# A change to a kernel

A Trainium2 kernel in Tile for eight cores. Each change is traced through the code before it is run; then its result is given, and at the end why.

## The inputs

From the reference program:

~~~python
kernel_name = 'mk_conv_seq_d1_conv_nchw256_4e88a3'
~~~

The reference program's inputs, by name, type and shape, before any split over the cores:

~~~text
x: bfloat16 [32, 256, 80, 80]
L0_conv_w1: bfloat16 [128, 256]
L0_conv_bn1_g: bfloat16 [128]
L0_conv_bn1_b: bfloat16 [128]
L0_conv_bn1_m: bfloat16 [128]
L0_conv_bn1_v: bfloat16 [128]
L0_conv_router_w: bfloat16 [4, 128]
L0_conv_router_b: bfloat16 [4]
L0_conv_ew: bfloat16 [4, 128, 128, 3, 3]
L0_conv_ebn_g: bfloat16 [4, 128]
L0_conv_ebn_b: bfloat16 [4, 128]
L0_conv_ebn_m: bfloat16 [4, 128]
L0_conv_ebn_v: bfloat16 [4, 128]
L0_conv_w3: bfloat16 [256, 128]
L0_conv_bn3_g: bfloat16 [256]
L0_conv_bn3_b: bfloat16 [256]
L0_conv_bn3_m: bfloat16 [256]
L0_conv_bn3_v: bfloat16 [256]
~~~

## The kernel

This version passes the check below.

~~~python
from concourse import bass, mybir
from concourse.libnrt import PhysicalAddress, get_dma_mask_from_physical, logical_to_physical_core_id
from concourse.masks import make_identity
BF = mybir.dt.bfloat16
F32 = mybir.dt.float32
ALU = mybir.AluOpType
ACTF = mybir.ActivationFunctionType
AX = mybir.AxisListType
NB = 4
T = 800
H2 = 400
TT = 100
NT = T // TT
NX = 8
ND = 6
UNITS = 33
AL = 2
E = 4
EPS = 0.001
P0 = "L0_conv_"
def input_shard_spec():
    return {}
def _pa(logical):
    return PhysicalAddress.from_phys(logical_to_physical_core_id(logical, 0))
def kernel(tc, ins, outs):
    nc = tc.nc
    out = outs[0]
    POOL = mybir.EngineType.Pool
    pid = nc.partition_id()
    is0 = pid == 0
    not0 = pid != 0
    oo = out[:].rearrange("b (h c) y x -> b c h (y x)", h=2)
    xx = ins["x"][:].rearrange("b (h c) y x -> b c h (y x)", h=2)
    with (
        tc.sbuf_pool(name="const", bufs=1) as cp,
        tc.sbuf_pool(name="slots", bufs=1) as sp,
        tc.sbuf_pool(name="xin", bufs=3) as xp,
        tc.sbuf_pool(name="work", bufs=2) as wp,
        tc.sbuf_pool(name="yes", bufs=5) as yp,
        tc.sbuf_pool(name="fin", bufs=3) as fp,
        tc.sbuf_pool(name="route", bufs=2) as rp,
        tc.psum_pool(name="mm", bufs=4) as pp,
    ):
        x0 = [sp.tile([128, 2 * H2], BF, name=f"x0{i}") for i in range(2)]
        xring = [sp.tile([128, 2 * T], BF, name=f"xr{i}") for i in range(NX)]
        slots = [sp.tile([128, 8, 2 * T], BF, name=f"slot{i}") for i in range(NB)]
        ident = cp.tile([128, 128], BF, name="ident")
        xgs, xis, parts, wds, yes, prs, pos, sos, fins = {}, {}, {}, {}, {}, {}, {}, {}, {}
        def place(u, r):
            return (0, r * T + u * H2, H2) if u < 2 else (u - 1, r * T, T)
        def ntok(u):
            return H2 if u < 2 else T
        def xtile(u):
            return x0[u][:] if u < 2 else xring[u % NX][:]
        def hv(ap, n):
            return ap[:, :2 * n].rearrange("p (h t) -> p h t", h=2)
        def jv(ap, n):
            return ap[:, :n].rearrange("p (j t) -> p j t", t=H2)
        def conv(u):
            n = ntok(u)
            nj = n // H2
            xt = hv(xtile(u), n)
            ps = pp.tile([128, 2, 512], F32, name="ps", tag="mm")
            for k in range(2):
                for j in range(nj):
                    nc.tensor.matmul(ps[:, j, :H2], lhsT=w1T[:, k, :], rhs=xt[:, k, j * H2:(j + 1) * H2], start=(k == 0), stop=(k == 1))
            xis[u] = xi = fp.tile([128, T], BF, name="xi")
            nc.scalar.activation(out=jv(xi, n), in_=ps[:, :nj, :H2], func=ACTF.Silu, scale=sc[:, 0:1], bias=sh[:, 0:1])
        def route_l(u):
            xi = xis[u]
            nt = ntok(u) // TT
            pl = pp.tile([128, NT, E], F32, name="pl", tag="mm")
            for t in range(nt):
                nc.tensor.matmul(pl[:TT, t, :], lhsT=xi[:, t * TT:(t + 1) * TT], rhs=rwT[:], start=True, stop=True)
            def small(name, *shape):
                return rp.tile([128, NT, *shape], F32, name=name)[:TT, :nt]
            L = small("L", E)
            nc.vector.tensor_tensor(out=L, in0=pl[:TT, :nt], in1=rbt[:TT, :nt], op=ALU.add)
            parts[u] = L, small("rank", E), small("mask", E), small("ml", E), rp.tile([128, NT], F32, name="s2")[:TT, :nt], small("d", E), small("gt", E, E), small("eq", E, E)
        def route_steps(u):
            L, rank, mask, ml, s2, d, gt, eq = parts[u]
            nt = ntok(u) // TT
            v = nc.vector
            lj = L.unsqueeze(2).to_broadcast([TT, nt, E, E])
            le = L.unsqueeze(3).to_broadcast([TT, nt, E, E])
            return [
                lambda: v.tensor_tensor(out=eq, in0=lj, in1=le, op=ALU.is_equal),
                lambda: v.tensor_tensor(out=gt, in0=lj, in1=le, op=ALU.is_gt),
                lambda: v.tensor_tensor(out=eq, in0=eq, in1=tri[:TT, :nt], op=ALU.mult),
                lambda: v.tensor_tensor(out=gt, in0=gt, in1=eq, op=ALU.add),
                lambda: v.tensor_reduce(out=rank, in_=gt, axis=AX.X, op=ALU.add),
                lambda: v.tensor_scalar(out=mask, in0=rank, scalar1=1.5, scalar2=None, op0=ALU.is_lt),
                lambda: v.tensor_tensor(out=ml, in0=mask, in1=L, op=ALU.mult),
                lambda: v.tensor_reduce(out=s2, in_=ml, axis=AX.X, op=ALU.add),
                lambda: v.scalar_tensor_tensor(out=d, in0=s2.unsqueeze(2).to_broadcast([TT, nt, E]), scalar=-0.5, in1=L, op0=ALU.mult, op1=ALU.add),
            ]
        def run(steps):
            for f in steps:
                f()
        def route_r(u):
            run(route_steps(u)[:5])
        def route_m(u):
            run(route_steps(u)[5:])
        def route_t(u):
            L, rank, mask, ml, s2, d, gt, eq = parts[u]
            nt = ntok(u) // TT
            nc.scalar.activation(out=d, in_=d, func=ACTF.Tanh)
            wds[u] = wd = rp.tile([128, NT, E], BF, name="wd")
            nc.vector.scalar_tensor_tensor(out=wd[:TT, :nt], in0=d, scalar=1.0, in1=mask, op0=ALU.add, op1=ALU.mult)
        def expert(u, e):
            xi, n = xis[u], ntok(u)
            nj = n // H2
            pe_ = pp.tile([128, 2, 512], F32, name="pe_", tag="mm")
            for j in range(nj):
                nc.tensor.matmul(pe_[:, j, :H2], lhsT=ewT[:, e, :], rhs=xi[:, j * H2:(j + 1) * H2], start=True, stop=True)
            yes[u, e] = ye = yp.tile([128, T], BF, name="ye")
            nc.scalar.activation(out=jv(ye, n), in_=pe_[:, :nj, :H2], func=ACTF.Silu, scale=sc[:, 1 + e:2 + e], bias=sh[:, 1 + e:2 + e])
        def weigh(u, e):
            if e == 0:
                prs[u] = wp.tile([128, E, T], BF, name="pr")
            wd, ye, pr, n = wds[u], yes[u, e], prs[u], ntok(u)
            pb = pp.tile([128, 2, 512], F32, name="pb", tag="mm")
            for t in range(n // TT):
                j, q = divmod(t, NT // 2)
                nc.tensor.matmul(pb[:, j, q * TT:(q + 1) * TT], lhsT=wd[:TT, t, e:e + 1].to_broadcast([TT, 128]), rhs=ident[:TT, :TT], start=True, stop=True)
            nc.vector.tensor_tensor(out=jv(pr[:, e, :], n), in0=pb[:, :n // H2, :H2], in1=jv(ye, n), op=ALU.mult)
        def proj(u, e):
            pr = prs[u]
            for h in range(2):
                if e == 0:
                    pos[u, h] = pp.tile([128, 2, 512], F32, name="po", tag="mm")
                for j in range(ntok(u) // H2):
                    nc.tensor.matmul(pos[u, h][:, j, :H2], lhsT=w3T[:, h, :], rhs=pr[:, e, j * H2:(j + 1) * H2], start=(e == 0), stop=(e == E - 1))
        def last_act(u):
            n = ntok(u)
            for h in range(2):
                sos[u, h] = so = wp.tile([128, T], BF, name="so")
                nc.scalar.activation(out=jv(so, n), in_=pos[u, h][:, :n // H2, :H2], func=ACTF.Silu, scale=sc[:, 5 + h:6 + h], bias=sh[:, 5 + h:6 + h])
        def add_steps(u):
            n = ntok(u)
            fins[u] = fp.tile([128, 2 * T], BF, name="fin")
            fin, xt = hv(fins[u], n), hv(xtile(u), n)
            return [
                lambda: nc.vector.tensor_tensor(out=fin[:, 0, :], in0=sos[u, 0][:, :n], in1=xt[:, 0, :], op=ALU.add),
                lambda: nc.vector.tensor_tensor(out=fin[:, 1, :], in0=sos[u, 1][:, :n], in1=xt[:, 1, :], op=ALU.add),
            ]
        def last_add(u):
            run(add_steps(u))
        def xsrc(u, r):
            b, c, n = place(u, r)
            return xx[b][:, :, c:c + n]
        def senders(u):
            h = 1 + (u + NX - NB) % 7
            order = [2, 4, 6, 1, 5, 3, 7]
            return order if u < 2 else [q for q in order if q != h] + [h]
        def send(u):
            s = u % NB
            n = ntok(u)
            slot, fin = slots[s], fins[u]
            helped = range(ND, UNITS)
            lx, sx = u + 6, u + NX - NB
            if lx in helped:
                xgs[lx] = xp.tile([128, 2 * T], BF, name="xg")
            for arm in tc.SwitchCoreId([POOL], n=128):
                r = arm.logical % 8
                base = arm.logical - r
                me = int(arm)
                if r == 0:
                    if NB <= u + AL < UNITS:
                        z = (u + AL) % NB
                        done = u + AL - NB
                        free = 0xFFFF
                        peers = []
                        for q in (4, 5, 6, 7, 1, 2, 3):
                            to = _pa(base + q)
                            bit = 1 << ((get_dma_mask_from_physical(me, to.phys) & free).bit_length() - 1)
                            free &= ~bit
                            peers.append((to, bit))
                        to, bit = peers[0]
                        cc.remote_sem_update(ack[z], pid=to.pnc, routing_id=to.rid, dma_engine_mask=bit, release=[slots[z][:]] + ([xtile(done)] if done >= 2 else []))
                        cc.remote_dma_fused([
                            bass.RemoteDMATransfer(dma_engine_mask=bit, srcs=[], dsts=[bass.Dst(None, rid=to.rid, pnc=to.pnc, write_sem=ack[z].sem)])
                            for to, bit in peers[1:]
                        ])
                    total = {q: bin(get_dma_mask_from_physical(_pa(base + q).phys, me)).count("1") for q in range(1, 8)}
                    for q in senders(u):
                        cc.wait_inc(recv[s * 7 + q - 1], total[q], acquire=[slot[:, q:q + 1, :2 * n]])
                    if sx in helped:
                        cc.wait_inc(xrecv[sx % NX], total[1 + sx % 7], acquire=[xtile(sx)])
                else:
                    to = _pa(base)
                    mask = get_dma_mask_from_physical(me, to.phys)
                    if u >= NB:
                        cc.wait_inc(ack[s], 1, block_collective=True)
                    cc.remote_dma(slot[:, r, :2 * n], fin[:, :2 * n], remote_sem=recv[s * 7 + r - 1], pid=to.pnc, routing_id=to.rid, dma_engine_mask=mask)
                    if sx in helped and r == 1 + sx % 7:
                        cc.remote_dma(xtile(sx), xgs[sx][:], remote_sem=xrecv[sx % NX], pid=to.pnc, routing_id=to.rid, dma_engine_mask=mask)
                    if lx in helped:
                        nc.gpsimd.dma_start(out=hv(xtile(lx), T), in_=xsrc(lx, r))
                        if r == 1 + lx % 7:
                            nc.gpsimd.dma_start(out=hv(xgs[lx], T), in_=xsrc(lx, 0))
            for r in [0] + senders(u):
                b, c, n = place(u, r)
                src = hv(fin[:] if r == 0 else slot[:, r], n)
                nc.sync.dma_start(out=oo[b][:, :, c:c + n], in_=src, cond=is0)
        vec1 = cp.tile([4, 128], BF, name="vec1")
        for i, n in ((2, "bn1_m"), (1, "bn1_b")):
            nc.gpsimd.dma_start(out=vec1[i:i + 1, :], in_=ins[P0 + n][:].unsqueeze(0))
        with tc.collective(replica_groups=[list(range(8))], shared_outs=[s[:] for s in slots] + [x[:] for x in xring], sems=8 * NB + NX) as cc:
            recv, ack, xrecv = cc.sems[:7 * NB], cc.sems[7 * NB:8 * NB], cc.sems[8 * NB:]
            def load(u):
                b, c, n = place(u, 0)
                nc.sync.dma_start(out=hv(xtile(u), n), in_=xx[b][:, :, bass.ds(pid * T + c, n)])
            w1r = cp.tile([128, 256], BF, name="w1r")
            vece = cp.tile([16, 128], BF, name="vece")
            vec3 = cp.tile([8, 128], BF, name="vec3")
            rwr = cp.tile([4, 128], BF, name="rwr")
            rbb = cp.tile([128, E], BF, name="rbb")
            ewr = cp.tile([128, E, 1152], BF, name="ewr")
            w3r = cp.tile([128, 2, 128], BF, name="w3r")
            w1T = cp.tile([128, 2, 128], BF, name="w1T")
            rwT = cp.tile([128, E], BF, name="rwT")
            ewT = cp.tile([128, E, 128], BF, name="ewT")
            w3T = cp.tile([128, 2, 128], BF, name="w3T")
            vt = cp.tile([128, 28], F32, name="vt")
            sc = cp.tile([128, 7], F32, name="sc")
            sh = cp.tile([128, 7], F32, name="sh")
            var = cp.tile([128, 7], F32, name="var")
            half = cp.tile([128, 7], F32, name="half")
            rbt = cp.tile([128, NT, E], F32, name="rbt")
            tri = cp.tile([128, NT, E, E], F32, name="tri")
            warm = cp.tile([128, 1], F32, name="warm")
            def tr(dst, src, n, m, act=False):
                ps = pp.tile([128, 128], BF, name="tps", tag="mm")
                nc.tensor.transpose(ps[:m, :n], src, ident[:n, :n])
                if act:
                    nc.scalar.copy(dst, ps[:m, :n])
                else:
                    nc.vector.tensor_copy(dst, ps[:m, :n])
            def tr2(dst, src):
                ps = pp.tile([128, 2, 128], BF, name="tps2", tag="mm")
                for i in range(2):
                    nc.tensor.transpose(ps[:, i, :], src[i], ident[:])
                nc.scalar.copy(dst, ps[:])
            def tr_ew(e):
                tr2(ewT[:, e:e + 2, :], [ewr[:, e + i, :].rearrange("o (c k) -> o c k", k=9)[:, :, 4] for i in range(2)])
            def scales_a(o, n, base):
                s = slice(o, o + n)
                nc.vector.tensor_scalar(out=var[:, s], in0=vt[:, base + 3 * n:base + 4 * n], scalar1=EPS, scalar2=None, op0=ALU.add)
                nc.gpsimd.tensor_tensor(out=var[:, s], in0=var[:, s], in1=half[:, s], op=ALU.pow)
            def scale_steps(o, n, base):
                s = slice(o, o + n)
                v = nc.vector
                return [
                    lambda: v.tensor_tensor(out=sc[:, s], in0=var[:, s], in1=vt[:, base:base + n], op=ALU.mult),
                    lambda: v.tensor_tensor(out=sh[:, s], in0=sc[:, s], in1=vt[:, base + 2 * n:base + 3 * n], op=ALU.mult),
                    lambda: v.tensor_tensor(out=sh[:, s], in0=vt[:, base + n:base + 2 * n], in1=sh[:, s], op=ALU.subtract),
                ]
            def spin(k):
                ps = pp.tile([128, 128], F32, name="spin", tag="mm")
                for _ in range(k):
                    nc.tensor.matmul(ps[:], lhsT=ident[:], rhs=ident[:], start=True, stop=True)
            ew = ins[P0 + "ew"][:]
            def load_ew(e):
                nc.sync.dma_start(out=ewr[:, e], in_=ew[e].rearrange("o c a b -> o (c a b)"))
            with tc.manual_schedule():
                load(0)
                for i, n in ((3, "bn1_v"), (0, "bn1_g")):
                    nc.scalar.dma_start(out=vec1[i:i + 1, :], in_=ins[P0 + n][:].unsqueeze(0))
                nc.scalar.dma_start(out=w1r[:], in_=ins[P0 + "w1"][:])
                nc.scalar.dma_start(out=ewr[:, 0], in_=ew[0].rearrange("o c a b -> o (c a b)"))
                make_identity(nc, ident[:])
                nc.gpsimd.dma_start(out=rwr[:], in_=ins[P0 + "router_w"][:])
                load_ew(1)
                for eng, i, n in ((nc.sync, 3, "ebn_v"), (nc.sync, 0, "ebn_g"), (nc.gpsimd, 2, "ebn_m"), (nc.gpsimd, 1, "ebn_b")):
                    eng.dma_start(out=vece[4 * i:4 * i + 4, :], in_=ins[P0 + n][:])
                nc.vector.memset(warm[:], 0.0)
                nc.scalar.activation(out=warm[:], in_=warm[:], func=ACTF.Silu)
                nc.sync.dma_start(out=rbb[:], in_=ins[P0 + "router_b"][:].unsqueeze(0).to_broadcast([128, E]))
                load_ew(2)
                load_ew(3)
                load(1)
                for i, n in enumerate(("bn3_g", "bn3_b", "bn3_m", "bn3_v")):
                    nc.sync.dma_start(out=vec3[2 * i:2 * i + 2, :], in_=ins[P0 + n][:].rearrange("(h c) -> h c", h=2))
                nc.sync.dma_start(out=w3r[:], in_=ins[P0 + "w3"][:].rearrange("(h o) c -> o h c", h=2))
                for u in range(2, ND):
                    load(u)
                nc.vector.memset(half[:], -0.5)
                nc.vector.memset(tri[:], 0.0)
                for e in range(1, E):
                    nc.vector.memset(tri[:, :, e, 0:e], 1.0)
                spin(14)
                tr(vt[:, 0:4], vec1[:], 4, 128)
                scales_a(0, 1, 0)
                tr2(w1T[:], [w1r[:, k * 128:(k + 1) * 128] for k in range(2)])
                run(scale_steps(0, 1, 0))
                conv(0)
                tr(rwT[:], rwr[:], 4, 128)
                nc.vector.tensor_copy(rbt[:], rbb[:].unsqueeze(1).to_broadcast([128, NT, E]))
                tr(vt[:, 4:20], vece[:], 16, 128)
                scales_a(1, 4, 4)
                spin(4)
                route_l(0)
                a, b = route_steps(0), scale_steps(1, 4, 4)
                run([a[0], a[1], a[2], b[0], a[3], b[1], a[4], b[2], a[5], a[6], a[7], a[8]])
                tr_ew(0)
                expert(0, 0)
                route_t(0)
                spin(4)
                expert(0, 1)
                tr_ew(2)
                weigh(0, 0)
                expert(0, 2)
                tr(vt[:, 20:28], vec3[:], 8, 128)
                weigh(0, 1)
                scales_a(5, 2, 20)
                tr2(w3T[:], [w3r[:, h, :] for h in range(2)])
                expert(0, 3)
                weigh(0, 2)
                run(scale_steps(5, 2, 20))
                nc.vector.tensor_scalar(out=sc[:, 5:7], in0=sc[:, 5:7], scalar1=0.5, scalar2=None, op0=ALU.mult)
                weigh(0, 3)
                conv(1)
                for e in range(E):
                    proj(0, e)
                last_act(0)
                route_l(1)
                a, b = route_steps(1), add_steps(0)
                run(a[:5] + [b[0], a[5], b[1]])
                for arm in tc.SwitchCoreId([POOL], n=128):
                    if arm.logical % 8 == 0:
                        cc.wait_entry_barrier(synchronizes=[k[:] for k in slots])
                send(0)
                run(a[6:])
                expert(1, 0)
                route_t(1)
                expert(1, 1)
                weigh(1, 0)
                expert(1, 2)
                weigh(1, 1)
                expert(1, 3)
                weigh(1, 2)
                conv(2)
                proj(1, 0)
                weigh(1, 3)
                for e in range(1, E):
                    proj(1, e)
                last_act(1)
                route_l(2)
                a, b = route_steps(2), add_steps(1)
                run(a[:5] + [b[0], a[5], b[1]])
                send(1)
                run(a[6:])
                expert(2, 0)
                route_t(2)
                expert(2, 1)
                weigh(2, 0)
                expert(2, 2)
                weigh(2, 1)
                expert(2, 3)
                weigh(2, 2)
                conv(3)
                proj(2, 0)
                weigh(2, 3)
                for e in range(1, E):
                    proj(2, e)
                last_act(2)
                route_l(3)
                a, b = route_steps(3), add_steps(2)
                run(a[:5] + [b[0], a[5], b[1]])
                send(2)
                run(a[6:])
                expert(3, 0)
                route_t(3)
                conv(4)
            with tc.manual_schedule(engines={mybir.EngineType.PE, mybir.EngineType.Activation, mybir.EngineType.DVE}):
                for u in range(3, UNITS):
                    more = u + 1 < UNITS
                    weigh(u, 0)
                    if u > 3:
                        last_add(u - 1)
                        send(u - 1)
                    expert(u, 1)
                    if more:
                        route_l(u + 1)
                    weigh(u, 1)
                    expert(u, 2)
                    weigh(u, 2)
                    if more:
                        route_r(u + 1)
                    expert(u, 3)
                    if u + 2 < UNITS:
                        conv(u + 2)
                    proj(u, 0)
                    weigh(u, 3)
                    if more:
                        expert(u + 1, 0)
                    for e in range(1, E):
                        proj(u, e)
                    if more:
                        route_m(u + 1)
                        route_t(u + 1)
                    last_act(u)
                last_add(UNITS - 1)
                send(UNITS - 1)
~~~

## The check

Each version is built for the chip and then run in the instruction-level simulator with its race detector on. The run must end, and the outputs must be finite and agree with the reference within bounds. A version can fail by a data race, a semaphore race, a deadlock, NaN or inf, wrong values, a read of memory that it has not written, or a refusal by the build. The simulator fills memory that was never written with NaN and refuses most reads of bytes that still belong to an earlier tile. Tile gives a tile its slot at its first write; tiles of one tag take their slots in the order in which the code first writes them, while other ready work may be reordered; a deadlock over slots is found when the kernel is built.

## Change 1, to the kernel above

~~~diff
--- before.py
+++ after.py
@@ -203,15 +203,14 @@
                 b, c, n = place(u, r)
                 src = hv(fin[:] if r == 0 else slot[:, r], n)
                 nc.sync.dma_start(out=oo[b][:, :, c:c + n], in_=src, cond=is0)
-        vec1 = cp.tile([4, 128], BF, name="vec1")
-        for i, n in ((2, "bn1_m"), (1, "bn1_b")):
-            nc.gpsimd.dma_start(out=vec1[i:i + 1, :], in_=ins[P0 + n][:].unsqueeze(0))
         with tc.collective(replica_groups=[list(range(8))], shared_outs=[s[:] for s in slots] + [x[:] for x in xring], sems=8 * NB + NX) as cc:
             recv, ack, xrecv = cc.sems[:7 * NB], cc.sems[7 * NB:8 * NB], cc.sems[8 * NB:]
             def load(u):
                 b, c, n = place(u, 0)
                 nc.sync.dma_start(out=hv(xtile(u), n), in_=xx[b][:, :, bass.ds(pid * T + c, n)])
             w1r = cp.tile([128, 256], BF, name="w1r")
+            vec1v = cp.tile([1, 128], BF, name="vec1v")
+            vec1 = cp.tile([3, 128], BF, name="vec1")
             vece = cp.tile([16, 128], BF, name="vece")
             vec3 = cp.tile([8, 128], BF, name="vec3")
             rwr = cp.tile([4, 128], BF, name="rwr")
@@ -237,13 +236,16 @@
                     nc.scalar.copy(dst, ps[:m, :n])
                 else:
                     nc.vector.tensor_copy(dst, ps[:m, :n])
-            def tr2(dst, src):
+            def tr2(dst, src, act=True):
                 ps = pp.tile([128, 2, 128], BF, name="tps2", tag="mm")
                 for i in range(2):
                     nc.tensor.transpose(ps[:, i, :], src[i], ident[:])
-                nc.scalar.copy(dst, ps[:])
+                if act:
+                    nc.scalar.copy(dst, ps[:])
+                else:
+                    nc.vector.tensor_copy(dst, ps[:])
             def tr_ew(e):
-                tr2(ewT[:, e:e + 2, :], [ewr[:, e + i, :].rearrange("o (c k) -> o c k", k=9)[:, :, 4] for i in range(2)])
+                tr(ewT[:, e, :], ewr[:, e, :].rearrange("o (c k) -> o c k", k=9)[:, :, 4], 128, 128, act=True)
             def scales_a(o, n, base):
                 s = slice(o, o + n)
                 nc.vector.tensor_scalar(out=var[:, s], in0=vt[:, base + 3 * n:base + 4 * n], scalar1=EPS, scalar2=None, op0=ALU.add)
@@ -264,22 +266,25 @@
             def load_ew(e):
                 nc.sync.dma_start(out=ewr[:, e], in_=ew[e].rearrange("o c a b -> o (c a b)"))
             with tc.manual_schedule():
+                row = lambda n: ins[P0 + n][:].unsqueeze(0)
+                nc.scalar.dma_start(out=vec1v[:], in_=row("bn1_v"))
+                nc.scalar.dma_start(out=w1r[:], in_=ins[P0 + "w1"][:])
+                nc.scalar.dma_start(out=vec1[0:1, :], in_=row("bn1_g"))
                 load(0)
-                for i, n in ((3, "bn1_v"), (0, "bn1_g")):
-                    nc.scalar.dma_start(out=vec1[i:i + 1, :], in_=ins[P0 + n][:].unsqueeze(0))
-                nc.scalar.dma_start(out=w1r[:], in_=ins[P0 + "w1"][:])
-                nc.scalar.dma_start(out=ewr[:, 0], in_=ew[0].rearrange("o c a b -> o (c a b)"))
+                nc.scalar.dma_start(out=vec1[2:3, :], in_=row("bn1_m"))
+                nc.scalar.dma_start(out=vec1[1:2, :], in_=row("bn1_b"))
                 make_identity(nc, ident[:])
                 nc.gpsimd.dma_start(out=rwr[:], in_=ins[P0 + "router_w"][:])
-                load_ew(1)
+                load(1)
                 for eng, i, n in ((nc.sync, 3, "ebn_v"), (nc.sync, 0, "ebn_g"), (nc.gpsimd, 2, "ebn_m"), (nc.gpsimd, 1, "ebn_b")):
                     eng.dma_start(out=vece[4 * i:4 * i + 4, :], in_=ins[P0 + n][:])
                 nc.vector.memset(warm[:], 0.0)
                 nc.scalar.activation(out=warm[:], in_=warm[:], func=ACTF.Silu)
+                load_ew(0)
+                load_ew(1)
                 nc.sync.dma_start(out=rbb[:], in_=ins[P0 + "router_b"][:].unsqueeze(0).to_broadcast([128, E]))
                 load_ew(2)
                 load_ew(3)
-                load(1)
                 for i, n in enumerate(("bn3_g", "bn3_b", "bn3_m", "bn3_v")):
                     nc.sync.dma_start(out=vec3[2 * i:2 * i + 2, :], in_=ins[P0 + n][:].rearrange("(h c) -> h c", h=2))
                 nc.sync.dma_start(out=w3r[:], in_=ins[P0 + "w3"][:].rearrange("(h o) c -> o h c", h=2))
@@ -289,53 +294,62 @@
                 nc.vector.memset(tri[:], 0.0)
                 for e in range(1, E):
                     nc.vector.memset(tri[:, :, e, 0:e], 1.0)
-                spin(14)
-                tr(vt[:, 0:4], vec1[:], 4, 128)
+                spin(6)
+                tr(vt[:, 3:4], vec1v[:], 1, 128)
                 scales_a(0, 1, 0)
                 tr2(w1T[:], [w1r[:, k * 128:(k + 1) * 128] for k in range(2)])
+                spin(6)
+                tr(vt[:, 0:3], vec1[:], 3, 128)
                 run(scale_steps(0, 1, 0))
                 conv(0)
                 tr(rwT[:], rwr[:], 4, 128)
                 nc.vector.tensor_copy(rbt[:], rbb[:].unsqueeze(1).to_broadcast([128, NT, E]))
                 tr(vt[:, 4:20], vece[:], 16, 128)
                 scales_a(1, 4, 4)
-                spin(4)
+                conv(1)
+                spin(2)
                 route_l(0)
-                a, b = route_steps(0), scale_steps(1, 4, 4)
-                run([a[0], a[1], a[2], b[0], a[3], b[1], a[4], b[2], a[5], a[6], a[7], a[8]])
+                a = route_steps(0)
+                run(a[:3])
+                route_l(1)
+                b = scale_steps(1, 4, 4)
                 tr_ew(0)
                 expert(0, 0)
+                c = route_steps(1)
+                run([b[0], a[3], b[1], a[4], b[2], a[5], c[0], a[6], c[1], a[7], c[2], a[8], c[3]])
+                tr_ew(1)
                 route_t(0)
-                spin(4)
+                run(c[4:6])
+                spin(2)
                 expert(0, 1)
+                weigh(0, 0)
+                run(c[6:])
                 tr_ew(2)
-                weigh(0, 0)
+                expert(1, 0)
+                route_t(1)
+                weigh(0, 1)
                 expert(0, 2)
                 tr(vt[:, 20:28], vec3[:], 8, 128)
-                weigh(0, 1)
                 scales_a(5, 2, 20)
-                tr2(w3T[:], [w3r[:, h, :] for h in range(2)])
+                tr_ew(3)
+                weigh(0, 2)
                 expert(0, 3)
-                weigh(0, 2)
+                tr2(w3T[:], [w3r[:, h, :] for h in range(2)], act=False)
                 run(scale_steps(5, 2, 20))
                 nc.vector.tensor_scalar(out=sc[:, 5:7], in0=sc[:, 5:7], scalar1=0.5, scalar2=None, op0=ALU.mult)
-                weigh(0, 3)
-                conv(1)
-                for e in range(E):
+                for e in range(3):
+                    if e == 1:
+                        weigh(0, 3)
                     proj(0, e)
+                expert(1, 1)
+                weigh(1, 0)
+                proj(0, 3)
                 last_act(0)
-                route_l(1)
-                a, b = route_steps(1), add_steps(0)
-                run(a[:5] + [b[0], a[5], b[1]])
+                last_add(0)
                 for arm in tc.SwitchCoreId([POOL], n=128):
                     if arm.logical % 8 == 0:
                         cc.wait_entry_barrier(synchronizes=[k[:] for k in slots])
                 send(0)
-                run(a[6:])
-                expert(1, 0)
-                route_t(1)
-                expert(1, 1)
-                weigh(1, 0)
                 expert(1, 2)
                 weigh(1, 1)
                 expert(1, 3)
~~~

### Trace

1. The diff, hunk by hunk.
 - Hunk 1: drops `vec1 = [4, 128]` and its two Pool DMAs; adds `vec1v` [1,128] and `vec1` [3,128] in `cp`.
 - Hunk 2: `tr2` gains `act`; `tr_ew(e)` now transposes one expert through `tr` into `ewT[:, e, :]` (tag "mm").
 - Hunk 3: reorders preamble DMAs: bn1 rows and `w1r` on ACT, `load(1)` earlier, `ewr[:, 0]` moved to SP.
 - Hunk 4: splits the bn1 transpose (vt column 3, then 0:3), changes the spins, moves `conv(1)`, `route_l(1)` and the routing of unit 1 forward, regroups `scale_steps(1, 4, 4)`, interleaves experts and weighs of units 0 and 1, moves `proj` and `last_add(0)`. It touches tags mm, ye, xi, pr, wd, L and their fellows, and `sc`, `sh`, `vt`, `ewT`.

2. bn1 rows. `vec1v` gets bn1_v; `vec1` rows 0, 1, 2 get bn1_g, bn1_b, bn1_m. `tr(vt[:, 3:4], vec1v[:], 1, 128)` gives column 3, and `tr(vt[:, 0:3], vec1[:], 3, 128)` gives columns 0 to 2. `scales_a(0, 1, 0)` reads `vt[:, 3:4]`, the variance. `scale_steps(0, 1, 0)` reads 0:1 (g), 2:3 (m) and 1:2 (b), and it runs after the second transpose. Odd counts of 2-byte elements: the Trainium skill's PSUM page says a transpose with an odd count zeroes the half-word after the last element. That is column 1 or column 3 of `ps`, which the copy of `ps[:m, :n]` never reads. All four columns are written before their readers.

3. Expert weights. `tr_ew(0)`, `(1)`, `(2)`, `(3)` are all called. Uses: expert(0,0) follows tr_ew(0); expert(0,1) follows tr_ew(1); expert(0,2) follows tr_ew(2); expert(0,3) follows tr_ew(3). expert(1,0) needs only column 0, and expert(1,1) needs column 1. `load_ew(0)` fills `ewr[:, 0]` before the transposes in the text. The strided source was already read with the same view by `tr2`, and the output fits [128,128] BF in a bank. No gap in `ewT`.

4. Routing order for units 0 and 1. Unit 0 runs a[0..2], then a[3], a[4], a[5], a[6], a[7], a[8]: nine steps in order. Unit 1 runs c[0], c[1], c[2], c[3], then `c[4:6]`, then `c[6:]`: also nine. `route_t(0)` follows a[8]; `route_t(1)` follows c[8]. Two units live at once in `rp` with bufs=2 fit, and L(2) comes after both units' early steps. wd(0) and wd(1) occupy two slots; wd(2) comes after weigh(0,3). The routing is complete.

5. Slots. xi: units 0, 1, then 2 at `conv(2)`; three slots, and `conv(3)` follows the last read of xi(0) in expert(0,3). ye in write order: 00, 01, 10, 02, 03, 11. The sixth needs a free slot of five, and ye00 is released by weigh(0,0) earlier. pr: unit 0 and unit 1 at weigh(1,0), two slots; pr(2) comes after proj(0,3).
 PSUM: each "mm" slot is 2 × 512 × 4 = 4096 bytes, two banks, four slots in the eight banks. From `proj(0, 0)` to `last_act(0)` two slots are held by `po`. In between, pb(0,3), pe_(1,1) and pb(1,0) are first written. Could three tiles in the two remaining slots make a cycle? pb(0,3) is released by the DVE product of weigh(0,3), whose inputs come from before it, so pb(1,0) can take that slot from the free pool. No wait there depends on `proj(0, 3)`. The cycle does not form if slots come from the free pool.

6. Scales for the experts: who writes `sc[:, 1:5]` and `sh[:, 1:5]` before the first read? `expert(u, e)` has `scale=sc[:, 1 + e:2 + e], bias=sh[:, 1 + e:2 + e]`. For `expert(0, 0)` that is `sc[:, 1:2]` and `sh[:, 1:2]`.
 The writers are b[0] (`out=sc[:, s]`), b[1] and b[2] (`out=sh[:, s]`) with s = 1:5. The other calls of `scale_steps` use s = 0:1 and s = 5:7. `scales_a(1, 4, 4)` writes `var` only.
 Old order: `run([... b[0] ... b[1] ... b[2] ...])`, then `tr_ew(0)`, then `expert(0, 0)`.
 New order: `b = scale_steps(1, 4, 4)`, `tr_ew(0)`, `expert(0, 0)`, `c = route_steps(1)`, then `run([b[0], a[3], b[1], ...])`. The assignment to `b` only builds lambdas; nothing is emitted until `run`.

7. Does anything else close that gap? Dependencies are tracked as instructions are emitted. When the activation of `expert(0, 0)` is emitted, the only earlier write of `sc` or `sh` is column 0, from `run(scale_steps(0, 1, 0))`. So the activation gets no read-after-write edge to b[0] or b[2]. Those later writes instead get a write-after-read edge: the DVE must wait for the ACT read of column 1. The order is therefore fixed the wrong way round: ACT reads first on every schedule. No memset touches `sc` or `sh`, and `cp` has bufs=1, so the bytes of column 1 hold nothing written under this tile.
 The activation computes func(scale × in + bias) with both operands unwritten, and its result goes to ye(0,0), pr(0), `po` and the output of unit 0. The experts after b (expert(0,1) on, and expert(1,0)) read good columns.

8. Remaining places. `tr2(w3T, ..., act=False)` copies bf16 PSUM to SBUF on the Vector engine, which may read any dtype from PSUM. `scale_steps(5, 2, 20)` and the 0.5 multiply come before `last_act(0)`. `add_steps(0)` now runs whole as `last_add(0)` after `last_act(0)` and before the entry barrier and `send(0)`, so `fin` is written before it is sent. The tail `run(a[6:])` of unit 1 is gone, and c[6:] replaces it. `vec3` and `rbb` keep their writers. Semaphores are untouched: `send` is not edited, and the counts of recv, ack and xrecv stay as they were.

9. Weighing. The split bn1 rows, expert transposes, routing lists, slots and sends all close. What stands is step 6: `expert(0, 0)` reads `sc[:, 1:2]` and `sh[:, 1:2]` before any instruction writes them, fixed by the dependency order and met on every core at the first expert. With never-written memory holding NaN, NaN would follow into unit 0's outputs; the fault itself, and the earliest event, is the read of unwritten memory. The forecast is a failure by that read, with NaN as its visible sequel.

Verdict before the run: it reads memory that it has not written, or goes out of bounds (chance of passing: 3 in 100).

### Result

The version read memory that it had not written, or went out of bounds.

~~~text
concourse.bass_interp.WorkerFailure: Worker process crashed during simulation: 1 (exit code 1), 2 (exit code 1), 3 (exit code 1), 4 (exit code 1), 5 (exit code 1), 6 (exit code 1), 7 (exit code 1), 8 (exit code 1)
Worker 1 raised RuntimeError: Attempt to read data for sbuf tensor sh_158 (id: 36) accessed memory that's uninitialized
(The other workers' errors are in this exception's `raised`, and on stderr.)
~~~

## Trying a fix

Step 6 found this fault. Worker 1's `sh_158` is the `sh` tile, whose columns 1:5 are written by `b[1]` and `b[2]`, both emitted after `expert(0, 0)` reads `bias=sh[:, 1:2]`. The scale column, written by `b[0]`, has the same slip.

~~~diff
--- before.py
+++ after.py
@@ -314,8 +314,9 @@
                 route_l(1)
                 b = scale_steps(1, 4, 4)
+                run([b[0], a[3], b[1], a[4], b[2]])
                 tr_ew(0)
                 expert(0, 0)
                 c = route_steps(1)
-                run([b[0], a[3], b[1], a[4], b[2], a[5], c[0], a[6], c[1], a[7], c[2], a[8], c[3]])
+                run([a[5], c[0], a[6], c[1], a[7], c[2], a[8], c[3]])
                 tr_ew(1)
                 route_t(0)
~~~

All three writers of the expert scales now precede `expert(0, 0)`, so its activation depends on them. `tr_ew(0)` and that expert put nothing on the Vector engine, so its order stays the same. Both units still run nine steps each. No slot or semaphore is added. The remaining risk is a fault after the first expert, since the crash hid everything later in the run; recounting finds no cycle over the four `mm` slots. Chance of passing: 92 in 100.

The patched version passed the check.

The run confirms that, with `b[0]`, `b[1]` and `b[2]` emitted ahead of `expert(0, 0)`, the build and simulator accept the rest, though the patched version was not run on a chip. The patch cures the fault and keeps the Vector engine's order. That activation now waits for `b[2]`, as it must, and `b[2]` stays behind `a[3]` and `a[4]` on the Vector engine. Running all of `b` ahead of `a[3]` would also supply the writers.

## Why change 1 failed

The rule comes from Tile's dependency tracking: an access depends only on accesses emitted before it, and building a list of lambdas emits nothing. Before the change, the `run` that held all of `b` stood above `tr_ew(0)` and `expert(0, 0)`, which protected the read. The order is wrong for a chip too: the expert would use whatever scale and bias those bytes held, and unit 0's results could be wrong (not run).

The trace in hindsight. The forecast was right. Step 6 decided it by asking who writes `sc[:, 1:5]` and `sh[:, 1:5]` before `expert(0, 0)`; step 7 showed that the order is fixed the wrong way round. The NaN that step 9 expected as a visible sequel was not reported: the simulator stopped at the read. Step 5 counts rightly, but its closing line "if slots come from the free pool" was conditional. The patched version keeps `weigh(0, 3)`, `expert(1, 1)` and `weigh(1, 0)` where the change put them and passed, which settles that doubt for the build and simulator.

To carry over. When a preamble is re-interleaved and steps are held in lists of lambdas, check that the `run` which emits each writer stands above the first call that reads its columns, not merely the line that builds the list.
